# Attention stage, layer 1: next group's maxima and exponentials moved ahead into the current group's running sums

A Trainium2 kernel in raw Bass, reviewed for correctness before it was run.

## The reference

~~~python
import numpy as np
import jax
import jax.numpy as jnp
def _softmax(x, axis=-1):
    return jax.nn.softmax(x, axis=axis)
def _gelu(x):
    return jax.nn.gelu(x, approximate=True)
def _silu(x):
    return jax.nn.silu(x)
def _sigmoid(x):
    return jax.nn.sigmoid(x)
def _layernorm(x, axis=-1, eps=1e-05):
    m = jnp.mean(x, axis=axis, keepdims=True)
    v = jnp.var(x, axis=axis, keepdims=True)
    return (x - m) / jnp.sqrt(v + eps)
def _scatter_add(tgt, idx, src, axis=0):
    return tgt.at[idx].add(src)
def _segment_sum(src, seg, n):
    return jax.ops.segment_sum(src, seg, n)
kernel_name = 'mk_gnn_preln_d2_gnn_r8_5284cc'
def setup_inputs(seed: int=0):
    np.random.seed(seed)
    _w = jnp.asarray
    def _rec_inputs():
        import jax
        import jax.numpy as jnp
        _gk = jax.random.key(seed)
        x = -0.0003713 + 1 * jax.random.normal(jax.random.fold_in(_gk, 1), (12500, 256), jnp.float32)
        src = jax.random.randint(jax.random.fold_in(_gk, 2), (200000,), 0, 12500, jnp.int32)
        dst = jnp.minimum((12500 * jax.random.uniform(jax.random.fold_in(_gk, 3), (200000,)) ** 2.0).astype(jnp.int32), 99999)
        _o = jnp.argsort(dst, stable=True)
        src = src[_o]
        dst = dst[_o]
        edge_attr_96 = -4.21973e-05 + 0.999841 * jax.random.normal(jax.random.fold_in(_gk, 12), (200000, 96), jnp.float32)
        return (x, src, dst, edge_attr_96)
    x, src, dst, edge_attr_96 = _rec_inputs()
    def _L0_gnn_setup():
        import jax, jax.numpy as jnp
        import numpy as np
        N_NODES = 6250
        N_EDGES = 100000
        EDGE_F = 96
        NODE_F = 256
        GLOB_F = 64
        HIDDEN = 1024
        N_GRAPHS = 8
        MLP_IN = NODE_F + 3 * EDGE_F + GLOB_F
        key = jax.random.key(seed)
        ks = jax.random.split(key, 9)
        x = jax.random.normal(ks[0], (N_NODES, NODE_F), dtype=jnp.float32)
        edge_attr = jax.random.normal(ks[1], (N_EDGES, EDGE_F), dtype=jnp.float32)
        u = jax.random.normal(ks[2], (N_GRAPHS, GLOB_F), dtype=jnp.float32)
        W1 = jax.random.normal(ks[3], (MLP_IN, HIDDEN), dtype=jnp.float32) * (1.0 / np.sqrt(MLP_IN))
        b1 = jax.random.normal(ks[4], (HIDDEN,), dtype=jnp.float32) * 0.01
        W2 = jax.random.normal(ks[5], (HIDDEN, NODE_F), dtype=jnp.float32) * (1.0 / np.sqrt(HIDDEN))
        b2 = jax.random.normal(ks[6], (NODE_F,), dtype=jnp.float32) * 0.01
        edge_index = jax.random.randint(ks[7], (2, N_EDGES), 0, N_NODES, dtype=jnp.int64 if jax.config.jax_enable_x64 else jnp.int32)
        batch = jnp.sort(jax.random.randint(ks[8], (N_NODES,), 0, N_GRAPHS, dtype=jnp.int32))
        return {'x': x, 'edge_attr': edge_attr, 'u': u, 'W1': W1, 'b1': b1, 'W2': W2, 'b2': b2, 'edge_index': edge_index, 'batch': batch}
    _L0_gnn_all = _L0_gnn_setup()
    _L0_gnn_in = {k: v for k, v in _L0_gnn_all.items() if k in ('u', 'W1', 'b1', 'W2', 'b2')}
    del _L0_gnn_all
    def _L1_gnn_setup():
        import jax, jax.numpy as jnp
        import numpy as np
        N = 6250
        E = 100000
        IN = 256
        HID = 64
        HEADS = 4
        OUT = 256
        NEG_SLOPE = 0.2
        def _gat_layer(x, src, dst, W, a_src, a_dst, b, heads, concat):
            n = x.shape[0]
            h = (x @ W).reshape(n, heads, -1)
            al_s = jnp.einsum('nhf,hf->nh', h, a_src)
            al_d = jnp.einsum('nhf,hf->nh', h, a_dst)
            e = jax.nn.leaky_relu(al_s[src] + al_d[dst], NEG_SLOPE)
            m = jax.lax.stop_gradient(jax.ops.segment_max(e, dst, num_segments=n))
            ex = jnp.exp(e - m[dst])
            denom = jax.ops.segment_sum(ex, dst, num_segments=n)
            alpha = ex / (denom[dst] + 1e-16)
            out = jax.ops.segment_sum(h[src] * alpha[:, :, None], dst, num_segments=n)
            out = out.reshape(n, -1) if concat else out.mean(axis=1)
            return out + b
        key = jax.random.key(seed)
        ks = jax.random.split(key, 12)
        s = 0.1
        return {'x': jax.random.normal(ks[0], (N, IN), jnp.float32), 'edge_index': jax.random.randint(ks[1], (2, E), 0, N, dtype=jnp.int32), 'W1': jax.random.normal(ks[2], (IN, HEADS * HID), jnp.float32) * s, 'att_src1': jax.random.normal(ks[3], (HEADS, HID), jnp.float32) * s, 'att_dst1': jax.random.normal(ks[4], (HEADS, HID), jnp.float32) * s, 'b1': jnp.zeros((HEADS * HID,), jnp.float32), 'W2': jax.random.normal(ks[5], (HEADS * HID, OUT), jnp.float32) * s, 'att_src2': jax.random.normal(ks[6], (1, OUT), jnp.float32) * s, 'att_dst2': jax.random.normal(ks[7], (1, OUT), jnp.float32) * s, 'b2': jnp.zeros((OUT,), jnp.float32)}
    _L1_gnn_all = _L1_gnn_setup()
    _L1_gnn_in = {k: v for k, v in _L1_gnn_all.items() if k in ('W1', 'att_src1', 'att_dst1', 'b1', 'W2', 'att_src2', 'att_dst2', 'b2')}
    del _L1_gnn_all
    return {'x': x, 'src': src, 'dst': dst, 'edge_attr_96': edge_attr_96, 'L0_gnn_u': _L0_gnn_in['u'], 'L0_gnn_W1': _L0_gnn_in['W1'], 'L0_gnn_b1': _L0_gnn_in['b1'], 'L0_gnn_W2': _L0_gnn_in['W2'], 'L0_gnn_b2': _L0_gnn_in['b2'], 'L1_gnn_W1': _L1_gnn_in['W1'], 'L1_gnn_att_src1': _L1_gnn_in['att_src1'], 'L1_gnn_att_dst1': _L1_gnn_in['att_dst1'], 'L1_gnn_b1': _L1_gnn_in['b1'], 'L1_gnn_W2': _L1_gnn_in['W2'], 'L1_gnn_att_src2': _L1_gnn_in['att_src2'], 'L1_gnn_att_dst2': _L1_gnn_in['att_dst2'], 'L1_gnn_b2': _L1_gnn_in['b2']}
def reference(x, src, dst, edge_attr_96, L0_gnn_u, L0_gnn_W1, L0_gnn_b1, L0_gnn_W2, L0_gnn_b2, L1_gnn_W1, L1_gnn_att_src1, L1_gnn_att_dst1, L1_gnn_b1, L1_gnn_W2, L1_gnn_att_src2, L1_gnn_att_dst2, L1_gnn_b2):
    import jax
    import jax.numpy as jnp
    def _L0_gnn_ref(x, edge_attr, u, W1, b1, W2, b2, edge_index, batch):
        import jax, jax.numpy as jnp
        import numpy as np
        N_NODES = 6250
        N_EDGES = 100000
        EDGE_F = 96
        NODE_F = 256
        GLOB_F = 64
        HIDDEN = 1024
        N_GRAPHS = 8
        MLP_IN = NODE_F + 3 * EDGE_F + GLOB_F
        col = edge_index[1]
        n = x.shape[0]
        out1 = jax.ops.segment_sum(edge_attr, col, num_segments=n)
        cnt = jax.ops.segment_sum(jnp.ones((edge_attr.shape[0], 1), edge_attr.dtype), col, num_segments=n)
        out2 = jax.ops.segment_max(edge_attr, col, num_segments=n)
        out2 = jnp.where(cnt > 0, out2, jnp.zeros_like(out2))
        out3 = out1 / jnp.maximum(cnt, 1.0)
        h = jnp.concatenate([x, out1, out2, out3, u[batch]], axis=1)
        h = jax.nn.relu(h @ W1 + b1) @ W2 + b2
        return h + x
    def _L1_gnn_ref(x, edge_index, W1, att_src1, att_dst1, b1, W2, att_src2, att_dst2, b2):
        import jax, jax.numpy as jnp
        import numpy as np
        N = 6250
        E = 100000
        IN = 256
        HID = 64
        HEADS = 4
        OUT = 256
        NEG_SLOPE = 0.2
        def _gat_layer(x, src, dst, W, a_src, a_dst, b, heads, concat):
            n = x.shape[0]
            h = (x @ W).reshape(n, heads, -1)
            al_s = jnp.einsum('nhf,hf->nh', h, a_src)
            al_d = jnp.einsum('nhf,hf->nh', h, a_dst)
            e = jax.nn.leaky_relu(al_s[src] + al_d[dst], NEG_SLOPE)
            m = jax.lax.stop_gradient(jax.ops.segment_max(e, dst, num_segments=n))
            ex = jnp.exp(e - m[dst])
            denom = jax.ops.segment_sum(ex, dst, num_segments=n)
            alpha = ex / (denom[dst] + 1e-16)
            out = jax.ops.segment_sum(h[src] * alpha[:, :, None], dst, num_segments=n)
            out = out.reshape(n, -1) if concat else out.mean(axis=1)
            return out + b
        n = x.shape[0]
        loop = jnp.arange(n, dtype=edge_index.dtype)
        ei = jnp.concatenate([edge_index, jnp.stack([loop, loop])], axis=1)
        src, dst = (ei[0], ei[1])
        h = _gat_layer(x, src, dst, W1, att_src1, att_dst1, b1, HEADS, True)
        h = jax.nn.elu(h)
        out = _gat_layer(h, src, dst, W2, att_src2, att_dst2, b2, 1, False)
        return out
    edge_index = jnp.stack([src, dst])
    batch0 = jnp.zeros((12500,), jnp.int32)
    h = jnp.maximum(_layernorm(x, axis=-1), 0.0)
    x = x + _L0_gnn_ref(h, edge_attr_96, L0_gnn_u, L0_gnn_W1, L0_gnn_b1, L0_gnn_W2, L0_gnn_b2, edge_index, batch0)
    h = jnp.maximum(_layernorm(x, axis=-1), 0.0)
    x = x + _L1_gnn_ref(h, edge_index, L1_gnn_W1, L1_gnn_att_src1, L1_gnn_att_dst1, L1_gnn_b1, L1_gnn_W2, L1_gnn_att_src2, L1_gnn_att_dst2, L1_gnn_b2)
    return x
_drawn_inputs = setup_inputs
def setup_inputs(seed=0):
    import zlib
    import numpy as np
    out = dict(_drawn_inputs(seed))
    spreads = {'L1_gnn_b1': (0.0, 0.1), 'L1_gnn_b2': (0.0, 0.1)}
    factors = {'L0_gnn_b1': 8.0, 'L0_gnn_b2': 8.0, 'L1_gnn_att_dst1': 3.874, 'L1_gnn_att_dst2': 5.247}
    for name, (base, spread) in spreads.items():
        noise = np.random.default_rng([zlib.crc32(name.encode()), seed]).standard_normal(out[name].shape)
        drawn = base * np.exp(spread * noise) if base else spread * noise
        out[name] = jnp.asarray(drawn.astype(out[name].dtype))
    for name, factor in factors.items():
        out[name] = (out[name] * factor).astype(out[name].dtype)
    return out
~~~

## The kernel before

This version passed the check below.

Parts that the change does not touch are left out, as marked.

~~~python
import numpy as np
from contextlib import ExitStack, contextmanager
import concourse.bass as bass
from concourse import mybir
F32 = mybir.dt.float32
BF16 = mybir.dt.bfloat16
I32 = mybir.dt.int32
ALU = mybir.AluOpType
ACT = mybir.ActivationFunctionType
AX = mybir.AxisListType
P = 128
XF = 256
EF = 96
BIG = 1e30
LN_EPS = 1e-5
PAD_NODE = 1 << 20
GROUP = 23
TAPER = (12, 6, 5)
SLOTS = 3
PARTS = 4
PD = XF // PARTS
ROW = XF + 8
class Shapes:
    def __init__(self, nodes, edges):
# ... lines 25 to 30 left out
        self.EAP = self.EA * P
        self.groups = []
        for size in [GROUP] * (self.EA // GROUP - 1) + list(TAPER):
            self.groups.append(Group(self.groups, size))
class Group:
    def __init__(self, earlier, size):
        self.n, self.size = len(earlier), size
        self.first = sum(g.size for g in earlier)
        self.end = self.first + size
        self.slot, self.use = self.n % SLOTS, self.n // SLOTS
        self.landed = 16 * (size + sum(g.size for g in earlier if g.slot == self.slot))
@contextmanager
def stage(nc, tag):
    used = []
    def sem(name):
        used.append(nc.alloc_semaphore(f"{tag}_{name}"))
        return used[-1]
    with ExitStack() as c:
        yield c, sem
    nc.clear_and_free_semaphores(used)
    nc.all_engine_barrier()
class Chain:
    def __init__(self, eng, sem):
        self.eng, self.sem, self.n = eng, sem, 0
    def mark(self, ins):
        ins.then_inc(self.sem, 1)
        self.n += 1
        return self.n
    def wait(self):
        self.eng.wait_ge(self.sem, self.n)
    def __call__(self, ins):
        self.mark(ins)
        self.wait()
def attention(nc, s, layer, H, keep, dr, io):
    EA = s.EA
    W = XF + 2 * H
    V = XF + H
    D = XF // H
    HP = H * P
    groups = s.groups
    last = groups[-1]
    table, rows_out, first = dr[f"table{layer}"], dr[f"sums{layer}"], dr[f"first{layer}"]
    with stage(nc, f"attention{layer}") as (c, sem):
        sb = lambda n, sh, dt=F32: c.enter_context(nc.sbuf_tensor(f"{n}{layer}", sh, dt))
        pb = lambda n, size=512: c.enter_context(nc.psum_tensor(f"{n}{layer}", [P, size], F32))
        rows = sb("rows_", [P, SLOTS, GROUP, ROW])
        ad = sb("ad_", [P, EA, H])
        own = sb("own_", [P, ROW])
        z = sb("z_", [P, GROUP, H])
        GH = GROUP * H
        zf = sb("zf_", [P, GH + H])
        carried_w = sb("carried_w_", [P, H])
        totals = sb("totals_", [P, PARTS, PD * (1 + GROUP)])
        mask = sb("mask_", [P, 2, PD * (1 + GROUP)])
        diag = sb("diag_", [P, H, P])
        flows = sb("flows_", [P, H, P])
        flowsT = sb("flowsT_", [P, H, P])
        top = sb("top_", [P, H])
        new = sb("new_", [P, H])
        old = sb("old_", [P, H])
        fix = sb("fix_", [P, ROW])
        turned = [pb(f"turned{i}_", 3 * 512) for i in range(2)]
        pB, pT = pb("pB_"), pb("pT_")
        pO = turned[0][:, 0:512]
        leaky = pB[:, 0:GROUP * H].rearrange("p (k h) -> p k h", h=H)
        fw = pB[:, P:P + H * GROUP].rearrange("p (h k) -> p h k", h=H)
        zm, fa = zf[:, 0:GH].rearrange("p (k h) -> p k h", h=H), zf[:, GH:GH + H]
        weights, fade = pT[:, 0:GH].rearrange("p (k h) -> p k h", h=H), pT[:, GH:GH + H]
        spare = rows[:, SLOTS - 1, :, :].rearrange("p k w -> p (k w)")
        nat, nat_prev = spare[:, 0:EA].bitcast(I32), spare[:, EA:2 * EA].bitcast(I32)
        lead, small = spare[:, 2 * EA:3 * EA], spare[:, 3 * EA:3 * EA + 4]
        lower = flows[:, 0, :]
        gath_in = [sem(f"gath_in{i}") for i in range(SLOTS)]
        stored = [sem(f"stored{i}") for i in range(SLOTS)]
        own_in, first_in, nat_in = sem("own_in"), sem("first_in"), sem("nat_in")
        ready, ends_ready, ends_spread, prepared = sem("ready"), sem("ends_ready"), sem("ends_spread"), sem("prepared")
        vec, zf_ready, w_ready = sem("vec_"), sem("zf_ready"), sem("w_ready")
        masked, summed, rowed = sem("masked"), sem("summed"), sem("rowed")
        tops_ready, tops_spread, fix_in, exponents, flows_ready = (sem(n) for n in ("tops_ready", "tops_spread", "fix_in", "exponents", "flows_ready"))
        flows_turned, flows_copied, carried, vec_t, fixed = (sem(n) for n in ("flows_turned", "flows_copied", "carried", "vec_t", "fixed"))
        block = c.enter_context(nc.Block())
        runs = lambda view: view.rearrange("(p e) -> p e", p=P)
        laid = lambda flat, size: flat[:, 0:PD * (1 + size)].rearrange("p (d k) -> p d k", k=1 + size)
        outv = rows_out.rearrange("(p e) f -> p (e f)", p=P)
        @block.sync
        def _(sp):
            if layer == 1:
                sp.dma_start(nat, runs(io["dst"][0:s.EAP])).then_inc(nat_in, 16)
                sp.dma_start(nat_prev, runs(io["dst_prev"][0:s.EAP])).then_inc(nat_in, 16)
            sp.wait_ge(keep["first_out"], 16 * s.NT * layer)
            sp.dma_start(ad[:, :, :].rearrange("p e h -> p (e h)"),
                         first[0:s.EAP, :].rearrange("(p e) h -> p (e h)", p=P)).then_inc(first_in, 16)
            for g in groups:
                sp.wait_ge(rowed, 2 * g.n + 2)
                sp.dma_start(outv[:, g.first * ROW:g.end * ROW],
                             rows[:, g.slot, 0:g.size, :].rearrange("p k w -> p (k w)")).then_inc(stored[g.slot], 16)
        @block.gpsimd
        def _(p):
            p.indirect_dma_start(out=own[:, :], out_offset=None, in_=table,
                                 in_offset=bass.IndirectOffsetOnAxis(ap=keep["dst0"][:, 0:1], axis=0)).then_inc(own_in, 16)
            for g in groups:
                if layer == 1 and g.n == SLOTS - 1:
                    p.wait_ge(prepared, 1)
                if g.use:
                    p.wait_ge(stored[g.slot], 16 * g.use)
                    p.wait_ge(summed, PARTS * (g.n - SLOTS + 1) + 1)
                for k in range(g.size):
                    e = g.first + k
                    p.indirect_dma_start(
                        out=rows[:, g.slot, k, :], out_offset=None, in_=table,
                        in_offset=bass.IndirectOffsetOnAxis(ap=keep["src"][:, e:e + 1], axis=0),
                    ).then_inc(gath_in[g.slot], 16)
            for i in range(SLOTS):
                p.wait_ge(stored[i], 16 * len(groups[i::SLOTS]))
            p.indirect_dma_start(out=fix[:, :], out_offset=None, in_=rows_out,
                                 in_offset=bass.IndirectOffsetOnAxis(ap=keep["head"][:, 0:1], axis=0)).then_inc(fix_in, 16)
            p.wait_ge(fixed, 1)
            p.indirect_dma_start(out=rows_out, out_offset=bass.IndirectOffsetOnAxis(ap=keep["head"][:, 0:1], axis=0),
                                 in_=fix[:, :], in_offset=None).then_inc(keep["sums_out"], 16)
        @block.tensor
        def _(pe):
            if layer == 1:
                pe.wait_ge(ends_ready, 1)
                pe.matmul(pB[:, 0:P], keep["ones"][:, :], diag[:, 0, :], start=True, stop=True).then_inc(ends_spread, 1)
            pe.wait_ge(tops_ready, 1)
            pe.matmul(pB[:, 0:HP], keep["ones"][:, :], diag[:, :, :].rearrange("p h q -> p (h q)"),
                      start=True, stop=True).then_inc(tops_spread, 1)
            pe.wait_ge(flows_ready, 2)
            for h in range(H):
                mm = pe.transpose(pT[:, h * P:(h + 1) * P], flows[:, h, :], keep["ident"][:, :])
            mm.then_inc(flows_turned, 1)
            pe.wait_ge(flows_copied, 1)
            pe.wait_ge(rowed, 2 * len(groups))
            ends = rows[:, last.slot, last.size - 1, :]
            for h in range(H):
                pe.matmul(pO[:, h * D:(h + 1) * D], flowsT[:, h, :], ends[:, h * D:(h + 1) * D], start=True, stop=True,
                          skip_group_check=True)
                mm = pe.matmul(pO[:, XF + h:XF + h + 1], flowsT[:, h, :], ends[:, XF + h:XF + h + 1], start=True, stop=True,
                               skip_group_check=True)
            mm.then_inc(carried, 1)
        @block.scalar
        def _(a):
            def spread_mask(g):
                if g.n > 1:
                    a.wait_ge(summed, PARTS * (g.n - 1))
                held = keep["same"][:, g.first:g.end].unsqueeze(1).to_broadcast([P, PD, g.size])
                a.activation(laid(mask[:, g.n % 2, :], g.size)[:, :, 1:], held, ACT.Copy).then_inc(masked, 1)
            if layer == 1:
                a.wait_ge(prepared, 1)
            spread_mask(groups[0])
            for g in groups:
                a.wait_ge(zf_ready, g.n + 1)
                both = GH + H if g.n else GH
                a.activation(pT[:, 0:both], zf[:, 0:both], ACT.Exp).then_inc(w_ready, 1)
                if g is not last:
                    spread_mask(groups[g.n + 1])
                for q in range(PARTS):
                    a.wait_ge(summed, PARTS * g.n + q + 1)
                    ins = a.activation(rows[:, g.slot, 0:g.size, q * PD:(q + 1) * PD],
                                       laid(totals[:, q, :], g.size)[:, :, 1:].rearrange("p d k -> p k d"), ACT.Copy)
                    if q % 2:
                        ins.then_inc(rowed, 1)
            a.wait_ge(exponents, 2)
            a.activation(flows[:, :, :], flows[:, :, :], ACT.Exp).then_inc(flows_ready, 1)
            a.activation(old[:, :], old[:, :], ACT.Exp).then_inc(flows_ready, 1)
            a.wait_ge(flows_turned, 1)
            a.activation(flowsT[:, :, :].rearrange("p h q -> p (h q)"), pT[:, 0:HP], ACT.Copy).then_inc(flows_copied, 1)
        @block.vector
        def _(v):
            link = Chain(v, vec)
            def prepare():
                chain = Chain(v, ready)
                same, off = keep["same"], keep["off"]
                v.wait_ge(nat_in, 32)
                chain(v.tensor_tensor(same[:, :], nat, nat_prev, ALU.is_equal))
                chain(v.tensor_copy(small[:, 0:1], nat[:, EA - 1:EA]))
                chain(v.tensor_scalar(diag[:, 0, :], keep["ident"][:, :], small[:, 0:1], None, ALU.mult))
                v.sem_inc(ends_ready, 1)
                chain(v.tensor_tensor_scan(lead[:, 1:EA], same[:, 1:EA], same[:, 1:EA], 1.0, ALU.mult, ALU.min))
                chain(v.tensor_reduce(small[:, 1:2], lead[:, 1:EA], AX.X, ALU.add))
                chain(v.scalar_tensor_tensor(out=keep["head"][:, :], in0=keep["pidx"][:, :], scalar=float(EA), in1=small[:, 1:2],
                                             op0=ALU.mult, op1=ALU.add))
                chain(v.memset(same[:, 0:1], 0.0))
                chain(v.tensor_scalar(off[:, 0:EA], same[:, :], -1.0, BIG, ALU.add, ALU.mult))
                chain(v.memset(off[:, EA:EA + 1], -BIG))
                chain(v.tensor_scalar(lower, keep["iota"][:, :], keep["pidx"][:, :], None, ALU.is_lt))
                chain(v.tensor_copy(small[:, 2:3], nat[:, 0:1]))
                v.wait_ge(ends_spread, 1)
                chain(v.scalar_tensor_tensor(out=keep["flow"][:, :], in0=pB[:, 0:P], scalar=small[:, 2:3], in1=lower,
                                             op0=ALU.is_equal, op1=ALU.mult))
                chain(v.tensor_scalar(keep["flow"][:, :], keep["flow"][:, :], -1.0, BIG, ALU.add, ALU.mult))
                v.sem_inc(prepared, 1)
            def destination_scores():
                v.wait_ge(first_in, 16)
                v.wait_ge(own_in, 16)
                link(v.tensor_copy(ad[:, 0, :], own[:, V:W]))
                for h in range(H):
                    link(v.tensor_tensor_scan(ad[:, :, h], keep["same"][:, :], ad[:, :, h], 0.0, ALU.mult, ALU.add))
            def before(g):
                return rows[:, groups[g.n - 1].slot, groups[g.n - 1].size - 1, :]
            def maxima(g):
                n = g.size
                here, off = rows[:, g.slot, 0:n, :], keep["off"]
                if n < GROUP:
                    v.wait_ge(summed, PARTS * (g.n - 1))
                    v.memset(laid(mask[:, g.n % 2, :], n)[:, :, 0], 0.0)
                v.wait_ge(gath_in[g.slot], g.landed)
                link(v.tensor_tensor(z[:, 0:n, :], here[:, :, XF:V], ad[:, g.first:g.end, :], ALU.add))
                link(v.scalar_tensor_tensor(out=leaky[:, 0:n, :], in0=z[:, 0:n, :], scalar=0.2, in1=z[:, 0:n, :],
# ... lines 240 to 251 left out
                                                 in1=here[:, 0, V:W], op0=ALU.add, op1=ALU.subtract)
                ins.then_inc(zf_ready, 1)
            def carry_weights(g):
                v.wait_ge(w_ready, g.n + 1)
                if g.n:
                    return link.mark(v.tensor_tensor(carried_w[:, :], before(g)[:, XF:V], fade, ALU.mult))
            def sum_weights(g, at):
                here = rows[:, g.slot, 0:g.size, :]
                if g.n:
                    v.wait_ge(vec, at)
                for h in range(H):
                    start = carried_w[:, h:h + 1] if g.n else 0.0
                    v.tensor_tensor_scan(here[:, :, XF + h], keep["same"][:, g.first:g.end], weights[:, 0:g.size, h],
                                         start, ALU.mult, ALU.add)
            def turn(g, q):
                h = q * H // PARTS
                into = laid(turned[q % 2], g.size)
                if g.n:
                    size = groups[g.n - 1].size
                    v.tensor_scalar(into[:, :, 0], laid(totals[:, q, :], size)[:, :, size], fade[:, h:h + 1], None, ALU.mult)
                else:
                    v.memset(into[:, :, 0], 0.0)
                return link.mark(v.tensor_tensor(into[:, :, 1:].rearrange("p d k -> p k d"), rows[:, g.slot, 0:g.size, q * PD:(q + 1) * PD],
                                                 weights[:, 0:g.size, h:h + 1].to_broadcast([P, g.size, PD]), ALU.mult))
            def add_up(g, q, at):
                v.wait_ge(vec, at)
                if not q:
                    v.wait_ge(masked, g.n + 1)
                if g.n and q % 2 == 0:
                    v.wait_ge(rowed, 2 * (g.n - 1) + q // 2 + 1)
                n = PD * (1 + g.size)
                v.tensor_tensor_scan(totals[:, q, 0:n], mask[:, g.n % 2, 0:n], turned[q % 2][:, 0:n], 0.0,
                                     ALU.mult, ALU.add).then_inc(summed, 1)
            def running_sums(g):
                carried_at = carry_weights(g)
                first = turn(g, 0)
                sum_weights(g, carried_at)
                second = turn(g, 1)
                add_up(g, 0, first)
                add_up(g, 1, second)
                v.wait_ge(summed, PARTS * g.n + 1)
                third = turn(g, 2)
                v.wait_ge(summed, PARTS * g.n + 2)
                fourth = turn(g, 3)
                add_up(g, 2, third)
                add_up(g, 3, fourth)
            if layer == 1:
                prepare()
            for i in range(2):
                v.memset(laid(mask[:, i, :], GROUP)[:, :, 0], 0.0)
            destination_scores()
            for g in groups:
                maxima(g)
                if g is last:
                    done = Chain(v, vec_t)
                    v.tensor_tensor(diag[:, :, :], keep["ident"][:, :].unsqueeze(1).to_broadcast([P, H, P]),
                                    rows[:, g.slot, g.size - 1, V:W].unsqueeze(2).to_broadcast([P, H, P]), ALU.mult).then_inc(tops_ready, 1)
                running_sums(g)
            v.wait_ge(tops_spread, 1)
            done(v.tensor_tensor(flows[:, :, :], pB[:, 0:HP].rearrange("p (h q) -> p h q", h=H),
                                 keep["flow"][:, :].unsqueeze(1).to_broadcast([P, H, P]), ALU.add))
            done(v.tensor_reduce(top[:, :], flows[:, :, :], AX.X, ALU.max))
            v.wait_ge(fix_in, 16)
            done(v.tensor_tensor(new[:, :], fix[:, V:W], top[:, :], ALU.max))
            v.tensor_tensor(flows[:, :, :], flows[:, :, :], new[:, :].unsqueeze(2).to_broadcast([P, H, P]),
                            ALU.subtract).then_inc(exponents, 1)
            v.tensor_tensor(old[:, :], fix[:, V:W], new[:, :], ALU.subtract).then_inc(exponents, 1)
            v.wait_ge(exponents, 2)
            done(v.tensor_copy(fix[:, V:W], new[:, :]))
            v.wait_ge(flows_ready, 2)
            done(v.tensor_tensor(fix[:, 0:XF].rearrange("p (h d) -> p h d", h=H), fix[:, 0:XF].rearrange("p (h d) -> p h d", h=H),
                                 old[:, :].unsqueeze(2).to_broadcast([P, H, D]), ALU.mult))
            done(v.tensor_tensor(fix[:, XF:V], fix[:, XF:V], old[:, :], ALU.mult))
            v.wait_ge(carried, 1)
            v.tensor_tensor(fix[:, 0:V], fix[:, 0:V], pO[:, 0:V], ALU.add).then_inc(fixed, 1)
            v.wait_ge(fixed, 1)
class At:
    def __init__(self, turn, k, per=2):
        self.turn, self.k, self.per = turn, k, per
        self.n = turn * per + k
        self.par = k % 2
        self.slot = k % per
        self.half = turn + k // per
    def plus(self, d):
        return At(self.turn, self.k + d, self.per)
def steps(eng, first, loop_first, loop_end, end, step, per=2):
    for n in range(first, loop_first):
        step(At(0, n, per), n)
    turns = max(0, (loop_end - loop_first) // per)
    if turns:
# ... lines 342 to 346 left out
def edge_chains(nc, s, io, dr, keep):
    NT, NP, ET = s.NT, s.NP, s.ET
    JB = 14
    NBL = NT // JB
    COUNTS = 3
    EW = s.EP // P
    G = next(g for g in range(16, 0, -1) if EW % g == 0)
    GB = G // 2
    BW = EW // 2
    BLOCKS = s.EP // 2
    NS = s.NT // 2
    HID = io["w1"].shape[1]
    HC = HID // P
    GF = io["u"].shape[1]
    N2 = 2 * P
    XB = 3
    NG = EW // G
    BUFS = 3
    with stage(nc, "edge_chains") as (c, sem):
        sb = lambda n, sh, dt=F32: c.enter_context(nc.sbuf_tensor(n, sh, dt))
# ... lines 367 to 397 left out
        pU = [c.enter_context(nc.psum_tensor(f"pU{i}", [P, 512], F32)) for i in range(3)]
# ... lines 399 to 420 left out
        beyond = sb("beyond", [P, NT])
        rows = sb("dst_rows", [P, 2, JB, P], I32)
        w1h = sb("w1h", [P, 2, HID])
        w1u = sb("w1u", [GF, HID])
# ... lines 425 to 438 left out
        pT = c.enter_context(nc.psum_tensor("pT_pre", [P, 2, N2], F32))
        pH = [c.enter_context(nc.psum_tensor(f"pH{i}", [P, 512], F32)) for i in range(4)]
# ... lines 441 to 456 left out
        rows_in = [sem("rows_in0"), sem("rows_in1")]
        rows_used, parts, vec_s = sem("rows_used"), sem("parts"), sem("vec_s")
        end_ready, end_turned, nodes_turned = sem("end_ready"), sem("end_turned"), sem("nodes_turned")
        shifted, counts_ready, counts_turned = sem("shifted"), sem("counts_ready"), sem("counts_turned")
        block = c.enter_context(nc.Block())
        LAST = (NG - 1) % BUFS
        eav = io["ea"].rearrange("(p e) f -> p e f", p=P)
        runv = dr["rows"][0:BLOCKS, :].rearrange("(p b) f -> p b f", p=P)
        xv = io["x"].rearrange("(s t p) f -> s p t f", p=P, t=2)
        PAIR = max(1, NG // NS)
        SPREADS = [(c0, min(512, ET - c0)) for c0 in range(0, ET, 512)]
        def counted_by(b):
            return -(-JB * (b + 1) // COUNTS) - 1
        FULL_AT = {PAIR * counted_by(b) + 6: b for b in range(NBL)}
        EDGES_AT = {g + 7: b for g, b in FULL_AT.items()}
        END_AT = max(EDGES_AT)
        TURN_AT = -(-END_AT // PAIR)
        NODES_AT, COUNTS_AT, BACK_AT = END_AT + 4, END_AT + 7, END_AT + 10
        BLOCKS_AT = BACK_AT + 1
        HEADS_AT = BACK_AT + 6
        assert HEADS_AT < NG and PAIR == 2 and EW <= ET and G % 2 == 0
        @block.sync
        def _(sp):
# ... lines 480 to 494 left out
            for q in range(2):
                sp.dma_start(dr["rows"][BLOCKS + q * P:BLOCKS + (q + 1) * P, :],
                             begin[:, :, :].rearrange("p m f -> p (m f)")).then_inc(blank_out, 16)
            for g in range(NG):
# ... lines 499 to 510 left out
                sp.dma_start(runv[:, g * GB:(g + 1) * GB, :],
                             run[:, g % BUFS, :, :, :].rearrange("p b m f -> p b (m f)")).then_inc(stored[g % BUFS], 16)
                if g % PAIR == PAIR - 1 and XB <= g // PAIR + XB < NS:
                    n = g // PAIR + XB
                    sp.wait_ge(h_ready, 2 * (n - XB) + 2)
# ... lines 516 to 519 left out
            for i in range(BUFS):
                sp.wait_ge(stored[i], 16 * len(range(i, NG, BUFS)) + 16 * (i == LAST))
            sp.wait_ge(blank_out, 32)
        @block.scalar
        def _(a):
# ... lines 525 to 552 left out
            def evict(n, ks):
                for k in ks:
                    a.wait_ge(product, HC * n + k + 1)
                    if k == 0 and n >= 2:
                        a.wait_ge(pre_out[n % 2], 16 * (n // 2))
                    a.activation(pre[:, n % 2, k, :], pH[k % 4][:, 0:N2], ACT.Identity, bias=b1[:, k:k + 1]).then_inc(evicted, 1)
# ... lines 559 to 575 left out
            a.wait_ge(bias_added, 1)
            a.wait_ge(spread_copied, len(SPREADS))
            a.wait_ge(nodes_ready, 2)
            for n in range(NS):
# ... lines 580 to 592 left out
            for i in range(2):
                a.wait_ge(pre_out[i], 16 * len(range(i, NS, 2)))
        @block.gpsimd
        def _(g):
# ... lines 597 to 608 left out
            for b in range(NBL):
# ... lines 610 to 612 left out
                for q in range(JB):
                    g.indirect_dma_start(
                        out=rows[:, b % 2, q, :], out_offset=None, in_=tiles_of("dst"),
                        in_offset=bass.IndirectOffsetOnAxis(ap=full_i[:, b * JB + q:b * JB + q + 1], axis=0),
                    ).then_inc(rows_in[b % 2], 16)
# ... lines 618 to 620 left out
            for i in range(BUFS):
                g.wait_ge(stored[i], 16 * len(range(i, NG, BUFS)) + 16 * (i == LAST))
            g.indirect_dma_start(out=fix[:, :, :].rearrange("p m f -> p (m f)"), out_offset=None, in_=dr["rows"],
                                 in_offset=bass.IndirectOffsetOnAxis(ap=head_i[:, 0:1], axis=0)).then_inc(fix_in, 16)
            g.wait_ge(fixed, 2)
            g.indirect_dma_start(out=dr["rows"], out_offset=bass.IndirectOffsetOnAxis(ap=head_i[:, 0:1], axis=0),
                                 in_=fix[:, :, :].rearrange("p m f -> p (m f)"), in_offset=None).then_inc(keep["fix_out"], 16)
        @block.tensor
        def _(pe):
# ... lines 630 to 640 left out
            def counts(n):
                if n == TURN_AT:
                    pe.wait_ge(end_ready, 1)
                    pe.transpose(pU[0][0:NT, 0:P], end[:, :], keep["ident"][:, :]).then_inc(end_turned, 1)
                if n == -(-NODES_AT // PAIR):
                    pe.wait_ge(nodes_turned, 1)
                    pe.matmul(pU[1][0:NT, 0:1], shift[0:NT, 0:NT], nodesT[:, P - 1:P], start=True, stop=True).then_inc(shifted, 1)
                if n == -(-COUNTS_AT // PAIR):
                    pe.wait_ge(counts_ready, 1)
                    pe.transpose(pU[0][:, 0:NT], cntT[:, :], keep["ident"][0:NT, 0:NT]).then_inc(counts_turned, 1)
            def turn(n):
                pe.wait_ge(h_ready, 2 * n + 2)
                if n >= 1:
                    pe.wait_ge(t_copied, n)
                for t in range(2):
                    for i in range(2):
                        mm = pe.transpose(pT[:, i, t * P:(t + 1) * P], hrow[:, n % 2, t, i * P:(i + 1) * P], keep["ident"][:, :])
                mm.then_inc(t_ready, 1)
            def multiply(n, ks):
# ... lines 660 to 687 left out
        def _(v):
# ... lines 689 to 719 left out
            def edges_of_tile(b):
# ... lines 721 to 724 left out
                v.wait_ge(rows_used, b + 1)
                v.tensor_reduce(part[:, js], le[:, :, :], AX.X, ALU.add).then_inc(parts, 1)
                v.wait_ge(parts, b + 1)
            def ends():
                done(v.scalar_tensor_tensor(out=end[:, :], in0=full_i[:, :], scalar=float(P), in1=part[:, :],
# ... lines 730 to 872 left out
def node_mlp(nc, s, io, dr, keep):
    NT, NS = s.NT, s.NT // 2
    HID = io["w1"].shape[1]
    HC = HID // P
    H = 4
    WG = XF + 2 * H
    N2 = 2 * P
    KK = HC // 2
    R = 3 * EF - 2 * P
    EA = s.EA
    BACK = 6
    with stage(nc, "node_mlp") as (c, sem):
        sb = lambda n, sh, dt=F32: c.enter_context(nc.sbuf_tensor(n, sh, dt))
        pb = lambda n: c.enter_context(nc.psum_tensor(n, [P, 512], F32))
# ... lines 887 to 949 left out
        LOOP = 19
        LOOP_END = LOOP + max(0, (NS - 2 - LOOP) // 2) * 2
# ... lines 952 to 958 left out
        def _(sp):
# ... lines 960 to 980 left out
            sp.dma_start(pre[:, 0, :, :], tile2(dr["pre"], 0)).then_inc(pre_in[0], 16)
            sp.dma_start(b2[:, :], io["b2"].unsqueeze(0).to_broadcast([P, XF])).then_inc(b2_in, 16)
            sp.dma_start(w2[:, :, :], io["w2"].rearrange("(k p) n -> p k n", p=P)).then_inc(w2_in, 16)
            sp.dma_start(dst0[:, :], io["dst"][0:s.EAP].rearrange("(p e) -> p e", p=P)[:, 0:1],
# ... lines 985 to 1103 left out
        def _(a):
# ... lines 1105 to 1131 left out
            for m, name in enumerate(("g1_src", "g1_dst")):
                a.dma_start(att[:, m, :], io[name].rearrange("h d -> (h d)").unsqueeze(0)
                            .to_broadcast([P, XF])).then_inc(wg_in, 16)
            a.dma_start(g2b[:, :], io["g2_b"].unsqueeze(0).to_broadcast([P, XF])).then_inc(g2b_in, 16)
            a.dma_start(g1b[:, 0:XF], io["g1_b"].unsqueeze(0).to_broadcast([P, XF])).then_inc(g1b_in, 16)
            a.dma_start(wg2[:, :, 0:XF], io["g2_w"].rearrange("(k p) n -> p k n", p=P)).then_inc(late_in, 16)
            for m, name in enumerate(("g2_src", "g2_dst")):
                a.dma_start(att2[:, m, :], io[name].rearrange("h d -> (h d)").unsqueeze(0)
                            .to_broadcast([P, XF])).then_inc(late_in, 16)
            all_steps(a, step)
        @block.vector
        def _(v):
# ... lines 1144 to 1149 left out
            def statistics(at, w, src):
# ... lines 1151 to 1157 left out
                v.wait_ge(stats[w], base + 4)
                v.tensor_scalar(var[:, w, :].unsqueeze(2), mv[:, w, :, 1:2], LN_EPS, None, ALU.add).then_inc(var_ready[w], 1)
            def inverse(at, w):
                v.wait_ge(root_ready[w], at.n + 1)
                v.reciprocal(rstd[:, w, :], root[:, w, :]).then_inc(stats[w], 1)
                v.wait_ge(stats[w], at.n * 5 + 5)
                v.scalar_tensor_tensor(out=nb[:, w, :].unsqueeze(2), in0=mv[:, w, :, 0:1], scalar=-1.0,
                                       in1=rstd[:, w, :].unsqueeze(2), op0=ALU.mult, op1=ALU.mult).then_inc(nb_ready[w], 1)
            def result(at, n):
                v.wait_ge(m2_ready, at.n + 1)
# ... lines 1168 to 1171 left out
            def biased(at, n):
# ... lines 1173 to 1176 left out
                v.tensor_tensor(x1b[:, at.par, :, :], x1[:, at.par, :, :],
                                g2b[:, :].unsqueeze(1).to_broadcast([P, 2, XF]), ALU.add).then_inc(x1b_ready, 1)
            def joined_edges(at, n):
                v.wait_ge(agg_in[at.par], at.half * 96 + 96)
# ... lines 1181 to 1214 left out
            def residual(at):
# ... lines 1216 to 1218 left out
                v.tensor_tensor(res[:, at.par, :, :], res[:, at.par, :, :],
                                b2[:, :].unsqueeze(1).to_broadcast([P, 2, XF]), ALU.add).then_inc(res_ready, 1)
            def step(at, n):
                nxt, prev = at.plus(1), at.plus(-1)
# ... lines 1223 to 1289 left out
PER = 7
class Shares:
    def __init__(self, nc, c, sem, s, layer, H, keep, dr):
# ... lines 1293 to 1296 left out
        sb = lambda n, sh: c.enter_context(nc.sbuf_tensor(f"{n}_c{layer}", sh, F32))
# ... lines 1298 to 1310 left out
    def own_scores(self, v, chain):
# ... lines 1312 to 1315 left out
        chain(v.tensor_scalar(self.none[:, :], keep["cnt"][:, :], 0.0, -BIG, ALU.is_equal, ALU.mult))
    def maxima(self, v, chain, ch):
        H, js = self.H, slice(ch * self.CH, (ch + 1) * self.CH)
        ga, gb = self.shares[:, 0, js, :], self.shares[:, 1, js, :]
# ... lines 1320 to 1338 left out
def close_first(nc, s, H, io, dr, keep):
    NT, NS = s.NT, s.NT // 2
    D = XF // H
    WG = XF + 2
    N2 = 2 * P
    BUFS = 4
    AHEAD = 10
    LATE = 3
    with stage(nc, "close_first") as (c, sem):
        sb = lambda n, sh, dt=F32: c.enter_context(nc.sbuf_tensor(f"{n}_c1", sh, dt))
        pb = lambda n: c.enter_context(nc.psum_tensor(f"{n}_c1", [P, 512], F32))
# ... lines 1350 to 1360 left out
        pO = [c.enter_context(nc.psum_tensor(f"pO{i}_c1", [P, 2, 512], F32)) for i in range(2)]
# ... lines 1362 to 1372 left out
        def _(sp):
# ... lines 1374 to 1384 left out
            for i in range(BUFS):
                sp.wait_ge(out_done[i], 16 * len(range(i, NS, BUFS)))
        @block.gpsimd
        def _(g):
# ... lines 1389 to 1449 left out
        def _(v):
# ... lines 1451 to 1454 left out
            for n in range(NS + 1):
                if n < NS:
# ... lines 1457 to 1460 left out
                    v.tensor_tensor(t1[:, n % 2, :, :].rearrange("p t (h d) -> p t h d", h=H),
                                    sh.acc[:, n // PER % 2, 2 * n % sh.CH:2 * n % sh.CH + 2, 0:XF].rearrange("p t (h d) -> p t h d", h=H),
                                    two(sh.shares[:, 0], n).unsqueeze(3).to_broadcast([P, 2, H, D]), ALU.mult).then_inc(summed, 1)
                    v.wait_ge(own_in[n % AHEAD], 16 * (n // AHEAD + 1))
                    v.tensor_tensor(own[:, n % 2, :, :].rearrange("p t (h d) -> p (t h) d", h=H),
                                    hrow[:, n % AHEAD, :, :].rearrange("p t (h d) -> p (t h) d", h=H),
                                    two(sh.shares[:, 1], n).rearrange("p t h -> p (t h)").unsqueeze(2)
                                    .to_broadcast([P, 2 * H, D]), ALU.mult).then_inc(own_ready, 1)
                    v.wait_ge(summed, n + 1)
                    v.wait_ge(own_ready, n + 1)
# ... lines 1471 to 1481 left out
def close_last(nc, s, H, io, dr, keep):
    NT, NS = s.NT, s.NT // 2
    BUFS = 6
    with stage(nc, "close_last") as (c, sem):
        sb = lambda n, sh, dt=F32: c.enter_context(nc.sbuf_tensor(f"{n}_c2", sh, dt))
# ... lines 1487 to 1499 left out
        def _(sp):
# ... lines 1501 to 1510 left out
            for i in range(BUFS):
                sp.wait_ge(out_done[i], 16 * len(range(i, NS, BUFS)))
        @block.gpsimd
        def _(g):
# ... lines 1515 to 1544 left out
def setup(nc, s, keep):
    with stage(nc, "setup") as (c, sem):
        diag = c.enter_context(nc.sbuf_tensor("diag", [P, P], I32))
        cols = c.enter_context(nc.sbuf_tensor("cols", [P, P], I32))
# ... lines 1549 to 1551 left out
        def _(g):
            g.iota(diag[:, :], pattern=[[1, P]], base=0, channel_multiplier=-1).then_inc(filled, 1)
            g.iota(cols[:, :], pattern=[[1, P]], base=0, channel_multiplier=0).then_inc(filled, 1)
            g.memset(keep["ones"][:, :], 1.0).then_inc(filled, 1)
            g.wait_ge(filled, 3)
        @block.vector
        def _(v):
            v.wait_ge(filled, 3)
            v.tensor_scalar(keep["ident"][:, :], diag[:, :], 0.0, None, ALU.is_equal).then_inc(filled, 1)
            v.tensor_copy(keep["iota"][:, :], cols[:, :]).then_inc(filled, 1)
            v.wait_ge(filled, 5)
def gnn_layer_then_gat(nc, s, io):
    H1, H2 = io["g1_src"].shape[0], io["g2_src"].shape[0]
    dram = lambda n, sh, dt=F32: nc.dram_tensor(n, sh, dt).ap()
# ... lines 1566 to 1571 left out
    with ExitStack() as c:
        sb = lambda n, sh, dt=F32: c.enter_context(nc.sbuf_tensor(n, sh, dt))
# ... lines 1574 to 1579 left out
        for name in ("fix_out", "first_out", "sums_out"):
            keep[name] = c.enter_context(nc.semaphore(name))
        setup(nc, s, keep)
        with ExitStack() as c2:
            keep["lone"] = c2.enter_context(nc.sbuf_tensor("k_lone", [P, 4, s.NT], F32))
# ... lines 1585 to 1590 left out
_NAMES = dict(L0_gnn_u="u", L0_gnn_W1="w1", L0_gnn_b1="b1", L0_gnn_W2="w2", L0_gnn_b2="b2",
              L1_gnn_W1="g1_w", L1_gnn_att_src1="g1_src", L1_gnn_att_dst1="g1_dst", L1_gnn_b1="g1_b",
              L1_gnn_W2="g2_w", L1_gnn_att_src2="g2_src", L1_gnn_att_dst2="g2_dst", L1_gnn_b2="g2_b")
def kernel(**inputs):
# ... lines 1595 to 1610 left out
    io = {n: nc.dram_tensor(f"in_{n}", a.shape, mybir.dt.from_np(a.dtype), kind="ExternalInput").ap()
          for n, a in arrays.items()}
    io["out"] = nc.dram_tensor("out_x", (s.NP, XF), F32, kind="ExternalOutput").ap()
# ... lines 1614 to 1617 left out
~~~

## The change

In the four-head attention layer, the Vector engine now computes group g+1's scores and running maxima between the last `turn` of group g and its last two scans. The Scalar engine takes that group's exponentials between the two halves of the row write-back. The weights are then ready when Vector reaches the next group, so neither engine waits on the other at the boundary. The second layer keeps the old order through the `ahead` flag.

~~~diff
--- before.py
+++ after.py
@@ -68,8 +68,9 @@
     D = XF // H
     HP = H * P
     groups = s.groups
     last = groups[-1]
+    ahead = layer == 1
     table, rows_out, first = dr[f"table{layer}"], dr[f"sums{layer}"], dr[f"first{layer}"]
     with stage(nc, f"attention{layer}") as (c, sem):
         sb = lambda n, sh, dt=F32: c.enter_context(nc.sbuf_tensor(f"{n}{layer}", sh, dt))
         pb = lambda n, size=512: c.enter_context(nc.psum_tensor(f"{n}{layer}", [P, size], F32))
@@ -174,23 +175,36 @@
                 if g.n > 1:
                     a.wait_ge(summed, PARTS * (g.n - 1))
                 held = keep["same"][:, g.first:g.end].unsqueeze(1).to_broadcast([P, PD, g.size])
                 a.activation(laid(mask[:, g.n % 2, :], g.size)[:, :, 1:], held, ACT.Copy).then_inc(masked, 1)
-            if layer == 1:
-                a.wait_ge(prepared, 1)
-            spread_mask(groups[0])
-            for g in groups:
+            def exponentials(g):
                 a.wait_ge(zf_ready, g.n + 1)
                 both = GH + H if g.n else GH
                 a.activation(pT[:, 0:both], zf[:, 0:both], ACT.Exp).then_inc(w_ready, 1)
-                if g is not last:
-                    spread_mask(groups[g.n + 1])
-                for q in range(PARTS):
+            def rows_back(g, parts):
+                for q in parts:
                     a.wait_ge(summed, PARTS * g.n + q + 1)
                     ins = a.activation(rows[:, g.slot, 0:g.size, q * PD:(q + 1) * PD],
                                        laid(totals[:, q, :], g.size)[:, :, 1:].rearrange("p d k -> p k d"), ACT.Copy)
                     if q % 2:
                         ins.then_inc(rowed, 1)
+            if layer == 1:
+                a.wait_ge(prepared, 1)
+            spread_mask(groups[0])
+            if ahead:
+                exponentials(groups[0])
+                spread_mask(groups[1])
+            for g in groups:
+                if not ahead:
+                    exponentials(g)
+                    if g is not last:
+                        spread_mask(groups[g.n + 1])
+                rows_back(g, range(0, PARTS // 2))
+                if ahead and g is not last:
+                    exponentials(groups[g.n + 1])
+                rows_back(g, range(PARTS // 2, PARTS))
+                if ahead and g.n + 2 < len(groups):
+                    spread_mask(groups[g.n + 2])
             a.wait_ge(exponents, 2)
             a.activation(flows[:, :, :], flows[:, :, :], ACT.Exp).then_inc(flows_ready, 1)
             a.activation(old[:, :], old[:, :], ACT.Exp).then_inc(flows_ready, 1)
             a.wait_ge(flows_turned, 1)
@@ -281,8 +295,11 @@
                     v.wait_ge(rowed, 2 * (g.n - 1) + q // 2 + 1)
                 n = PD * (1 + g.size)
                 v.tensor_tensor_scan(totals[:, q, 0:n], mask[:, g.n % 2, 0:n], turned[q % 2][:, 0:n], 0.0,
                                      ALU.mult, ALU.add).then_inc(summed, 1)
+            def spread_tops(g):
+                v.tensor_tensor(diag[:, :, :], keep["ident"][:, :].unsqueeze(1).to_broadcast([P, H, P]),
+                                rows[:, g.slot, g.size - 1, V:W].unsqueeze(2).to_broadcast([P, H, P]), ALU.mult).then_inc(tops_ready, 1)
             def running_sums(g):
                 carried_at = carry_weights(g)
                 first = turn(g, 0)
                 sum_weights(g, carried_at)
@@ -292,21 +309,25 @@
                 v.wait_ge(summed, PARTS * g.n + 1)
                 third = turn(g, 2)
                 v.wait_ge(summed, PARTS * g.n + 2)
                 fourth = turn(g, 3)
+                if ahead and g is not last:
+                    maxima(groups[g.n + 1])
                 add_up(g, 2, third)
                 add_up(g, 3, fourth)
             if layer == 1:
                 prepare()
             for i in range(2):
                 v.memset(laid(mask[:, i, :], GROUP)[:, :, 0], 0.0)
             destination_scores()
+            done = Chain(v, vec_t)
+            if ahead:
+                maxima(groups[0])
             for g in groups:
-                maxima(g)
+                if not ahead:
+                    maxima(g)
                 if g is last:
-                    done = Chain(v, vec_t)
-                    v.tensor_tensor(diag[:, :, :], keep["ident"][:, :].unsqueeze(1).to_broadcast([P, H, P]),
-                                    rows[:, g.slot, g.size - 1, V:W].unsqueeze(2).to_broadcast([P, H, P]), ALU.mult).then_inc(tops_ready, 1)
+                    spread_tops(g)
                 running_sums(g)
             v.wait_ge(tops_spread, 1)
             done(v.tensor_tensor(flows[:, :, :], pB[:, 0:HP].rearrange("p (h q) -> p h q", h=H),
                                  keep["flow"][:, :].unsqueeze(1).to_broadcast([P, H, P]), ALU.add))
~~~

## The check

The check is the build for the chip, then a run in the instruction-level simulator with its race detector on. The run must end, and the outputs must be finite and agree with the reference within bounds. The ways it can end:

A. it passes
B. a data race: two accesses to the same memory (SBUF, PSUM or DRAM) that nothing orders, a PSUM bank conflict among them
C. a semaphore race: a wait that different increments can meet, or an increment or clear that is not ordered with a wait and can change what the wait sees
D. deadlock or hang: instructions wait on each other for ever, whether the build finds the cycle, the simulator stops, or the run times out
E. NaN or inf turns up in an output or on the way
F. wrong values: finite, but they differ from the reference by more than the check allows
G. a read of memory that was never written or still holds another tile's data, or an access out of bounds
H. the build refuses the kernel: no space, an operand or instruction that the hardware rules do not allow, or a check of the builder such as low-precision accumulation
I. the chip stops the program with an error

## The review, before the run

**Deadlock, with `ahead`.** Scalar's order is `rows_back(g, 0..1)`, `exponentials(g+1)`, `rows_back(g, 2..3)`, `spread_mask(g+2)`.
- `exponentials(g+1)` needs `zf_ready >= g+2`. Vector reaches that increment after `add_up(g, 0)` and `add_up(g, 1)`, which need `masked >= g+1` and `rowed >= 2g-1`. Scalar issued both in earlier trips.
- `add_up(g, 2)` needs `rowed >= 2g`, from `rows_back(g-1, 2..3)`, already issued.
- The gather that `maxima(g+1)` waits for needs group g-2 stored and `summed >= 4(g-1)+1`. Both come earlier. No cycle.

**pT (weights, fade).** `exponentials(g+1)` overwrites what the turns of g and `sum_weights(g)` read. All of these are issued before `maxima(g+1)`. Its `link` waits on `vec` cover the four turn marks, and `zf_ready` carries that to Scalar. Vector next touches pT only after `w_ready >= g+2`. No bank conflict.

**zf, z, pB.** `carry_weights(g)` waited for `w_ready >= g+1`, so zf is free. PE uses pB only before `prepared` and after `tops_ready`, and `maxima(last)` precedes the latter. Safe.

**mask.** `spread_mask(g+2)` waits `summed >= 4(g+1)`, so the last reader, `add_up(g, 3)`, is done. The taper memset waits for group g-1's scans when it prepares g+1, and it writes the column Scalar does not. Safe.

**rows.** A gather into group g's slot needs its store and `add_up(g+1, 0)`. That follows `maxima(g+1)` and `carry_weights(g+1)`, the last readers of `before(g+1)`. Safe.

**totals, carried_w.** `turn(g+1, 0)` and `turn(g+1, 1)` read totals covered by the waits `summed >= 4g+1` and `4g+2`. The old reader of `carried_w`, `sum_weights(g)`, is covered by the links of `maxima(g+1)`. Safe.

**turned: least trusted.** `turned[0]` serves parts 0 and 2. Inside a group, reuse is guarded on the same engine: `v.wait_ge(summed, PARTS * g.n + 1)` stands between the scan of part 0 and `third = turn(g, 2)`.

Across groups there was never an explicit wait. `maxima(g+1)` ran after `add_up(g, 3)`, and its `link` waits completed both scans before `turn(g+1, 0)` wrote `turned[0]`. The change moves `maxima(g+1)` ahead of those scans.

The new Vector sequence is `add_up(g, 2)`, which reads `turned[0]`, then `add_up(g, 3)`, a wait on `w_ready >= g+2`, an unwaited `carried_w` product, and `turn(g+1, 0)`, which writes `turned[0]`.
- `w_ready` comes from an exponential that needs only `zf_ready`, raised before `add_up(g, 2)`, and follows Scalar work that needs only `summed >= 4g+2`.
- Nothing waits for `summed >= 4g+3`. For g = 0, `turn(1, 0)` starts with only `summed >= 2` proven, where 3 is needed.
- `turned[1]` escapes: `sum_weights(g+1)` waits on `carried_at`, marked after `add_up(g, 3)`.

So a Vector write of `turned[0]` is ordered after a Vector read by program order alone. The pipeline would probably give right values, since the write is three instructions later.

The question is whether the detector accepts program order for write-after-read on one engine. The kernel suggests not. The wait before `third` exists for this hazard. `v.wait_ge(exponents, 2)` before `done(v.tensor_copy(fix[:, V:W], new[:, :]))` guards only a same-engine read followed by a write. No unguarded case is visible in the version that passed.

**Numerics, shapes, build.** The arithmetic is unchanged, there is no new allocation, and the three-bank buffers hold exactly 64 × 24 = 1536 words.

Chances: A 0.29, B 0.62, C 0.02, D 0.03, E 0.005, F 0.015, G 0.01, H 0.005, I 0.005.

Forecast: B

## The result

The version failed with a data race.

~~~text
RaceCondition: Single-core race (core 0)
WRITE(turned0_1) without proper synchronization with prior op READ(turned0_1) which is DVE instruction #4237, but this WRITE is only synchronized with DVE instructions through #4236.
Prior Instruction I-20400 : DVE TensorScalarPtr wait:S[attention1_vec_]>=12 out=[dt.float32@totals_1_set+3072:[[6144, 128], [1, 1536]]] in=[dt.float32@mask_1_set:[[3072, 128], [1, 1536]], 0, dt.float32@turned0_1_set:[[1536, 128], [1, 1536]]] op0=AluOpType.mult reverse0=False op1=AluOpType.add reverse1=False apply_transpose=False is_tensor_scalar_addr=False is_scalar_tensor_tensor=True is_tensor_tensor_scan=True negate_second_output=False  update:S[attention1_summed]++1
Current Instruction I-20405 : DVE TensorScalarPtr out=[dt.float32@turned0_1_set:[[1536, 128], [24, 64]]] in=[dt.float32@totals_1_set+23:[[6144, 128], [24, 64]], dt.float32@pT_1_set+92:[[512, 128], [1, 1]]] op0=AluOpType.mult reverse0=False op1=AluOpType.bypass reverse1=False apply_transpose=False is_tensor_scalar_addr=False is_scalar_tensor_tensor=False is_tensor_tensor_scan=False negate_second_output=False 
~~~

## The repair

A later version passed the same check. Against the failing version:

~~~diff
--- before.py
+++ after.py
@@ -295,20 +295,24 @@
                     v.wait_ge(rowed, 2 * (g.n - 1) + q // 2 + 1)
                 n = PD * (1 + g.size)
                 v.tensor_tensor_scan(totals[:, q, 0:n], mask[:, g.n % 2, 0:n], turned[q % 2][:, 0:n], 0.0,
                                      ALU.mult, ALU.add).then_inc(summed, 1)
             def spread_tops(g):
                 v.tensor_tensor(diag[:, :, :], keep["ident"][:, :].unsqueeze(1).to_broadcast([P, H, P]),
                                 rows[:, g.slot, g.size - 1, V:W].unsqueeze(2).to_broadcast([P, H, P]), ALU.mult).then_inc(tops_ready, 1)
             def running_sums(g):
                 carried_at = carry_weights(g)
+                if ahead and g.n:
+                    v.wait_ge(summed, PARTS * (g.n - 1) + 3)
                 first = turn(g, 0)
                 sum_weights(g, carried_at)
+                if ahead and g.n:
+                    v.wait_ge(summed, PARTS * g.n)
                 second = turn(g, 1)
                 add_up(g, 0, first)
                 add_up(g, 1, second)
                 v.wait_ge(summed, PARTS * g.n + 1)
                 third = turn(g, 2)
                 v.wait_ge(summed, PARTS * g.n + 2)
                 fourth = turn(g, 3)
                 if ahead and g is not last:
                     maxima(groups[g.n + 1])
~~~

## Why

**The fault.** `turned[0]` serves parts 0 and 2 of every group. `add_up(g, 2)` reads it in a scan, and `turn(g+1, 0)` overwrites it. With `ahead` set, no wait between the two proves that the scan has finished.

Before the change, `maxima(g+1)` stood between them. Each `link(...)` call marks `vec` and waits for the mark. The first one came after both late scans, so its wait also covered them. The change moves `maxima(groups[g.n + 1])` in front of `add_up(g, 2, third)`, and that implicit ordering goes with it.

**The message decoded.**
- The prior READ writes `totals_1_set+3072`. One part is 64 × 24 = 1536 words, so this is part 2. The mask is at offset 0, so the group number is even.
- It waits for `vec` at 12. `destination_scores` makes 1 + 4 = 5 marks. The visible lines of `maxima` make at least two and the turns of group 0 four, so `vec` is at least 11 after group 0. Group 1 adds at least 2 + 5, so 12 cannot belong to group 2. The scan is `add_up(0, 2)`. Mark 12 being `third` implies four marks in `maxima(0)`, which is inferred because part of that function is left out.
- The WRITE covers column 0 (`[24, 64]`), reads `totals` at +23 and takes its scalar from `pT` at +92, which is GH = 23 × 4. That is the first instruction of `turn(1, 0)`.

**The order of events on Vector.**
1. `maxima(1)` ends with `ins.then_inc(zf_ready, 1)`.
2. `add_up(0, 2)` reads `turned[0]`.
3. `add_up(0, 3)` runs.
4. `carry_weights(1)` waits for `w_ready >= 2` and issues the `carried_w` product without waiting for it.
5. `turn(1, 0)` writes `turned[0]`.

The `w_ready` wait reaches back, through Scalar's exponential, to the `zf_ready` increment. In group 0 the scan follows that increment directly, with no other instruction issued between them. This fits the tool's count: synchronised through #4236, while the reader is #4237. The highest `summed` value waited for on that path is 2, and 3 is needed.

By the code every later boundary of this layer has the same gap. The run stopped at the first. The second layer keeps the old order.

**The repair.** `v.wait_ge(summed, PARTS * (g.n - 1) + 3)` before `first = turn(g, 0)` removes the reported race. For g = 1 it waits for 3, the increment carried by the part 2 scan. It is a real ordering on the reader's completion, so it cures the fault. It cannot deadlock, since the scan is issued earlier on the same engine.

The second wait, `v.wait_ge(summed, PARTS * g.n)` before `second = turn(g, 1)`, covers the same hazard on `turned[1]` against `add_up(g-1, 3)`. By the code `sum_weights` already waits for `vec` at `carried_at`, marked after that scan. If one completed Vector instruction vouches for all earlier ones, as the tool's word "through" suggests, this wait is redundant. The repair with the first wait alone is not run, so this stays open. The diff contains nothing else.

## On a chip

Harm on a chip is unlikely but not excluded by anything shown. The Trainium skill's page on VectorE perf modes measures stale data for a read after a write on this engine with no semaphore, but gives no case of one instruction's write overtaking an earlier instruction's read. Here, by the code, a whole 1536-element scan and the `carried_w` product stand between the reader and the writer.

## The review in hindsight

The review was right, down to the buffer, the part and the trip. It compared what used to stand between `add_up(g, 3)` and `turn(g+1, 0)` with what stands there after the change, then counted: "Nothing waits for `summed >= 4g+3`. For g = 0, `turn(1, 0)` starts with only `summed >= 2` proven, where 3 is needed." Scalar's `rows_back` does wait for that value, but after the exponential, and nothing on Vector's path to `turn(1, 0)` depends on it. The review's tracing of `w_ready` back to the `zf_ready` increment before the scan agrees with the tool's "through #4236".

What remained open was whether the detector accepts program order for a write after a read on one engine. The review inferred that it does not from the kernel's own waits, such as the one before `third = turn(g, 2)`, and the run confirmed it.

"`turned[1]` escapes" is neither confirmed nor refuted. The run stopped earlier, and the repair adds a wait there as well.

## What to carry to other kernels

When a block of instructions moves, list the waits inside it and ask which other buffers they were ordering by accident; here the waits of `maxima` protected `turned[0]`, which no printed line of `maxima` touches. For each reused buffer, find the last reader's increment, or one on a later compute instruction of its engine, and check with numbers that some wait before the next writer reaches it, or that an explicit drain covers the reader. In this run the detector did not accept program order on the Vector engine for a write after a read.
